# A change to a kernel

A Trainium2 kernel in raw Bass. Each change is traced through the code before it is run; then its result is given, and at the end why.

## The inputs

From the reference program:

~~~python
kernel_name = 'mk_cond_seq_d2_seqx_r4_9a159a'
~~~

The reference program's inputs, by name, type and shape:

~~~text
x: float32 [64, 64, 256]
cond_1024: float32 [64, 256]
mask_BxS_bf0: bool [64, 64]
L0_cond_Wqkv: float32 [256, 768]
L0_cond_Wproj: float32 [256, 256]
L0_cond_bproj: float32 [256]
L0_cond_W1: float32 [256, 1024]
L0_cond_b1: float32 [1024]
L0_cond_W2: float32 [1024, 256]
L0_cond_b2: float32 [256]
L0_cond_g1: float32 [256]
L0_cond_be1: float32 [256]
L0_cond_g2: float32 [256]
L0_cond_be2: float32 [256]
L0_cond_Wada: float32 [256, 1536]
L0_cond_bada: float32 [1536]
L1_cond_w_adaln1: float32 [512, 256]
L1_cond_b_adaln1: float32 [512]
L1_cond_w_adaln2: float32 [512, 256]
L1_cond_b_adaln2: float32 [512]
L1_cond_wq: float32 [256, 256]
L1_cond_bq: float32 [256]
L1_cond_wk: float32 [256, 256]
L1_cond_bk: float32 [256]
L1_cond_wv: float32 [256, 256]
L1_cond_bv: float32 [256]
L1_cond_wo: float32 [256, 256]
L1_cond_bo: float32 [256]
L1_cond_w1: float32 [1024, 256]
L1_cond_b1: float32 [1024]
L1_cond_w2: float32 [256, 1024]
L1_cond_b2: float32 [256]
~~~

## The kernel

This version passes the check below. Parts that the changes do not touch are left out, as marked.

~~~python
from contextlib import ExitStack
import numpy as np
import concourse.bass as bass
from concourse import mybir
F32 = mybir.dt.float32
BF16 = mybir.dt.bfloat16
U8 = mybir.dt.uint8
ALU = mybir.AluOpType
ACT = mybir.ActivationFunctionType
AX = mybir.AxisListType
P = 128
NSEQ, S, D = 64, 64, 256
H, HD = 16, 16
MLP = 1024
BS = 8
NB = NSEQ // BS
BT = BS * S
NT = BT // P
KT = D // P
MC = MLP // P
PAIRS = P // (2 * HD)
PP = H // 4
VW = 4 * HD + 2
# ... lines 24 to 28 left out
COLS = {}
for _name, _n in (("g1", 2), ("be1", 2), ("g2", 2), ("be2", 2), ("bada_sc_a", 2), ("bada_sh_a", 2),
                  ("bada_sc_m", 2), ("bada_sh_m", 2), ("b1_0", 8), ("sc1_1", 2), ("sh1_1", 2),
                  ("sc2_1", 2), ("sh2_1", 2), ("bq", 2), ("bk", 2), ("bv", 2), ("b1_1", 8),
# ... lines 33 to 35 left out
ROWS = ("bproj_0", "bproj_1", "b2_0", "b2_1", "bada_gt_a", "bada_gt_m")
class Step:
    def __init__(self, attn, mlp, nxt, before_attn=None, before_mlp=None, late=False):
        self.attn, self.mlp, self.nxt = attn, mlp, nxt
        self.before_attn, self.before_mlp, self.late = before_attn, before_mlp, late
def even_step(i):
    return Step((2 * i - 1, 0, i), (2 * i - 2, 1, i - 2), (2 * i, 1, i - 1), (1, i - 2), (0, i - 1))
def odd_step(i, last=False):
    nxt = (2 * i + 1, 1, i) if last else (2 * i + 1, 0, i + 1)
    return Step((2 * i, 1, i - 1), (2 * i - 1, 0, i), nxt, (0, i), (1, i - 2), late=last)
def schedule(eng, step):
    step(Step((0, 0, 0), None, (1, 0, 1)))
    step(Step((1, 0, 1), (0, 0, 0), (2, 1, 0), (0, 0), None, late=True))
# ... lines 49 to 56 left out
def wait(eng, sem, value):
    if isinstance(value, int) and value <= 0:
        return
    eng.wait_ge(sem, value)
def build(nc, a, out):
    with ExitStack() as ctx:
        def sb(name, shape, dt=F32):
            return ctx.enter_context(nc.sbuf_tensor(name, shape, dt))
        def sem(name):
            return ctx.enter_context(nc.semaphore(name))
# ... lines 67 to 70 left out
        causal = sb("causal", [P, S], BF16)
        cols = sb("cols", [P, NCOLS])
        rows = sb("rows", [P, len(ROWS), D])
        wqkv = [sb(f"wqkv{l}", [P, KT, 3 * D]) for l in range(2)]
        wproj = [sb(f"wproj{l}", [P, KT, D]) for l in range(2)]
        w1 = [sb(f"w1_{l}", [P, KT, MLP]) for l in range(2)]
        w2 = [sb(f"w2_{l}", [P, MC, D]) for l in range(2)]
        mod_mul = sb("mod_mul", [P, 2, 2, KT, NSEQ])
        mod_add = sb("mod_add", [P, 2, 2, KT, NSEQ])
# ... lines 80 to 82 left out
        condT = sb("condT", [P, KT, NSEQ])
        siluT = sb("siluT", [P, KT, NSEQ])
        col1 = sb("col1", [P, 8])
        gates = sb("gates", [NSEQ, 2, D])
# ... lines 87 to 93 left out
        xmT_a = sb("xmT_a", [P, KT, BT])
        stats_a_buf = sb("stats_a", [P, NT, 6])
# ... lines 96 to 98 left out
        qexp = sb("qexp", [P, KT, BS, PAIRS, S])
        kpar = sb("kpar", [P, KT, 2, BT])
        vals = sb("vals", [P, BS, PP, VW])
        probs = sb("probs", [P, 4, H // 2 * S])
        probsT = sb("probsT", [P, 2, H // 2 * S])
        row_max = sb("row_max", [P, 2, H // 2])
        recip = sb("recip", [P, 2, PP, 2])
        attn_n = sb("attn_n", [P, 2, PP, 2, HD])
        attnT = sb("attnT", [P, KT, BT])
        gated_a = sb("gated_a", [P, 2, D])
        pad_u8 = sb("pad_u8", [P, BT], U8)
        pad_bf = sb("pad_bf", [P, BT], BF16)
        gate_m = sb("gate_m", [P, NT, D])
        res_m = sb("res_m", [P, NT, D])
        xn_m = sb("xn_m", [P, NT, D])
        xmT_m = sb("xmT_m", [P, KT, BT])
        stats_m = sb("stats_m", [P, NT, 6])
        mv_m = sb("mv_m", [P, NT, 2])
        ve_m = sb("ve_m", [P, NT])
        rstd_m = sb("rstd_m", [P, NT])
        hid = sb("hid", [P, MC, BT])
        gated_m = sb("gated_m", [P, 2, D])
        tmp_mod = sb("tmp_mod", [P, 2, BT])
        wada = hid[:, 0:6, :].rearrange("p a b -> p (a b)").rearrange("p (k n) -> p k n", k=KT)
        wad1 = xmT_m[:, :, :].rearrange("p k n -> p (k n)").rearrange("p (k n) -> p k n", k=KT)
        wad2 = attnT[:, :, :].rearrange("p k n -> p (k n)").rearrange("p (k n) -> p k n", k=KT)
        bank_s = [ctx.enter_context(nc.psum_tensor(f"bank_s{i}", [P, 512], F32)) for i in range(2)]
# ... lines 126 to 131 stand in the diff
        wqkv_loaded, wproj_loaded, w1_loaded, w2_loaded = sems("wqkv_loaded"), sems("wproj_loaded"), sems("w1_loaded"), sems("w2_loaded")
        zeroed, setup_dve, setup_exp = sem("zeroed"), sem("setup_dve"), sem("setup_exp")
        bk_ready, pool_const = sem("bk_ready"), sem("pool_const")
        silu_ready, mods_done, gates_done, fold_done = sem("silu_ready"), sem("mods_done"), sem("gates_done"), sem("fold_done")
        tables_ready, gates_ready = sem("tables_ready"), sem("gates_ready")
        x_loaded, gate_a_loaded, gate_m_loaded = sem("x_loaded"), sem("gate_a_loaded"), sem("gate_m_loaded")
        pad_loaded, pad_ready = sem("pad_loaded"), sem("pad_ready")
        stored = sem("stored")
        stats_done_a, var_done_a, rstd_done_a, xn_done_a = sem("stats_done_a"), sem("var_done_a"), sem("rstd_done_a"), sem("xn_done_a")
        aggr_done_a = sem("aggr_done_a")
        xnT_done_a, mod_mul_a, mod_add_a = sem("xnT_done_a"), sem("mod_mul_a"), sem("mod_add_a")
        qk_done, v_done = sem("qk_done"), sem("v_done")
        q_act, q_dve, k_act, k_dve = sem("q_by_act"), sem("q_by_dve"), sem("k_by_act"), sem("k_by_dve")
        v_act, v_dve = sem("v_by_act"), sem("v_by_dve")
        scores_done, max_done, shifted, probs_ready = sem("scores_done"), sem("max_done"), sem("shifted"), sem("probs_ready")
        probsT_done, probsT_ready, pv_done, recip_done = sem("probsT_done"), sem("probsT_ready"), sem("pv_done"), sem("recip_done")
        attn_n_ready, attn_nT_done, attnT_ready = sem("attn_n_ready"), sem("attn_nT_done"), sem("attnT_ready")
# ... lines 149 to 162 left out
        def col(name, k=0):
            at = COLS[name][0] + k
            return cols[:, at:at + 1]
        def row(name):
            return rows[:, ROWS.index(name), :]
        block = ctx.enter_context(nc.Block())
        @block.sync
        def _(sp):
            def load_x(b):
                sp.dma_start(x_in[0][:, :, :], x_v[b]).then_inc(x_loaded, 16)
            def load_gate(which, dst, b, loaded):
                for s in range(2):
                    src = gate_v[which, b, s]
                    sp.dma_start(dst[s * S:(s + 1) * S, :, :], src.unsqueeze(0).to_broadcast([S, NT, D])).then_inc(loaded, 8 * 2)
            def load_pad(at):
                sp.dma_start(pad_u8[:, :], a["pad"][bass.ds(at, BT)].unsqueeze(0).to_broadcast([P, BT])).then_inc(pad_loaded, 16)
# ... lines 179 to 182 left out
            sp.dma_start(wada, a["wada"].rearrange("(k p) n -> p k n", p=P)).then_inc(wada_loaded, 16)
            sp.dma_start(wqkv[0][:, :, :], a["wqkv0"].rearrange("(k p) n -> p k n", p=P)).then_inc(wqkv_loaded[0], 16)
            sp.dma_start(identb[:, :], a["identb"]).then_inc(const_loaded, 16)
            sp.dma_start(causal[:, :], a["causal"]).then_inc(const_loaded, 16)
            sp.dma_start(rows[:, :, :], a["rows"].unsqueeze(0).to_broadcast([P, len(ROWS), D])).then_inc(rows_loaded, 16)
            sp.dma_start(wad1, a["wad1"].rearrange("(k p) n -> p k n", p=P)).then_inc(wad1_loaded, 16)
            sp.dma_start(wad2, a["wad2"].rearrange("(k p) n -> p k n", p=P)).then_inc(wad1_loaded, 16)
            for l in range(2):
                if l:
                    sp.dma_start(wqkv[l][:, :, :], a[f"wqkv{l}"].rearrange("(k p) n -> p k n", p=P)).then_inc(wqkv_loaded[l], 16)
                sp.dma_start(wproj[l][:, :, :], a[f"wproj{l}"].rearrange("(k p) n -> p k n", p=P)).then_inc(wproj_loaded[l], 16)
                sp.dma_start(w1[l][:, :, :], a[f"w1_{l}"].rearrange("(k p) n -> p k n", p=P)).then_inc(w1_loaded[l], 16)
                sp.dma_start(w2[l][:, :, :], a[f"w2_{l}"].rearrange("(k p) n -> p k n", p=P)).then_inc(w2_loaded[l], 16)
            sp.wait_ge(gates_ready, 2)
            sp.dma_start(gate_dram.rearrange("g s d -> s g d"), gates[:, :, :]).then_inc(stored, 16)
# ... lines 198 to 200 left out
            def step(st):
                if st.attn:
                    _, l, b = st.attn
                    more = not (isinstance(b, int) and b == NB - 1)
                    if st.nxt and st.nxt[1] == 1:
                        wait(sp, pad_ready, st.nxt[2])
# ... lines 207 to 209 left out
                    if st.nxt and st.nxt[1] == 1:
                        load_pad(st.nxt[2] * BT)
                if st.mlp:
                    _, lm, bm = st.mlp
                    if lm == 1:
                        wait(sp, mlp_out[1], NT * (bm + 1))
                        sp.dma_start(out_v[bm], x_out[:, :, :]).then_inc(stored, 16)
# ... lines 217 to 219 left out
                if st.mlp and lm == 0 and not (isinstance(bm, int) and bm == NB - 1):
                    wait(sp, down_gated, NT * (bm + 1))
                    load_gate(1, gate_m, bm + 1, gate_m_loaded)
            schedule(sp, step)
            sp.wait_ge(stored, 16 * (NB + 1))
        @block.tensor
        def _(pe):
            seen = set()
            def first_use(sem_, value=16):
                if sem_.name not in seen:
                    seen.add(sem_.name)
                    pe.wait_ge(sem_, value)
            def norm_transposes(which, n, xn, xn_done, done, banks, free):
                wait(pe, xn_done, NT * (n + 1))
                for k in range(KT):
                    free(k)
# ... lines 236 to 242 stand in the diff
                norm_transposes("a", n, xn_a, xn_done_a, xnT_done_a, bank_s, free)
            def transposes_m(m):
                def free(k):
                    if m_before[0] is not None:
                        lp, bp = m_before[0]
                        wait(pe, down_read[lp], NT * bp + 3 + k)
                norm_transposes("m", m, xn_m, xn_done_m, xnT_done_m, bank_l, free)
            m_before = [None]
            def qkv(n, l):
                first_use(wqkv_loaded[l])
# ... lines 253 to 290 stand in the diff
                pe.matmul(bank[:, :].rearrange("p (g k) -> p g k", k=S), identb[:, :], mask.unsqueeze(1).to_broadcast([P, H // 2, S]), start=True, stop=False)
                for j in range(KT):
                    for u in range(2):
                        pp = 2 * j + u
                        mm = pe.matmul(bank[:, pp * P:(pp + 1) * P].rearrange("p (e k) -> p e k", e=2), qexp[:, j, s, 2 * u:2 * u + 2, :].rearrange("p a q -> p (a q)"),
                                       kpar[:, j, :, s * S:(s + 1) * S], start=False, stop=(pp == PP - 1))
# ... lines 297 to 310 stand in the diff
                    if s >= 2:
                        wait(pe, proj_read[l], NT * before[2] + s // 2)
                    elif before[0] is not None:
                        wait(pe, proj_read[before[0]], NT * (before[1] + 1))
                for pp in range(PP):
                    mm = pe.matmul(bank_o[s % 2][:, pp * VW:(pp + 1) * VW], probsT[:, s % 2, pp * P:(pp + 1) * P], vals[:, s, pp, :], start=True, stop=True)
                mm.then_inc(pv_done, 1)
            def attn_transpose(n, s):
                wait(pe, attn_n_ready, 16 * n + 2 * s + 2)
                pe.transpose(bank_o[s % 2][:, OT0:OT0 + P], attn_n[:, s % 2, :, :, :].rearrange("p a e d -> p (a e d)"), ident[:, :]).then_inc(attn_nT_done, 1)
            def project(n, l, t):
                first_use(wproj_loaded[l])
                wait(pe, attnT_ready, BS * n + 2 * t + 2)
                for k in range(KT):
                    mm = pe.matmul(bank_o[0][:, 0:D], attnT[:, k, t * P:(t + 1) * P], wproj[l][:, k, :], start=(k == 0), stop=(k == KT - 1))
                mm.then_inc(proj_done, 1)
            def up(m, l, c):
                first_use(w1_loaded[l])
                if c == 0:
                    wait(pe, mod_add_m, KT * (m + 1))
                    wait(pe, mod_mul_m, KT * (m + 1))
                if c >= 2:
                    wait(pe, gelu_done, MC * m + c - 1)
# ... lines 334 to 350 stand in the diff
            for which, at in enumerate((1, 0, 4, 3)):
                for j in range(KT):
                    for k in range(KT):
                        c0 = at * D + j * P
                        o0 = (which * KT + j) * NSEQ
                        mm = pe.matmul(bank_s[0][:, o0:o0 + NSEQ], wada[:, k, c0:c0 + P], siluT[:, k, :], start=(k == 0), stop=(k == KT - 1))
# ... lines 357 to 363 stand in the diff
                w = (wad1, wad2)[which // 2]
                for j in range(KT):
                    for k in range(KT):
                        c0 = (which % 2) * D + j * P
                        o0 = (which * KT + j) * NSEQ
                        mm = pe.matmul(bank_l[0][:, o0:o0 + NSEQ], w[:, k, c0:c0 + P], condT[:, k, :], start=(k == 0), stop=(k == KT - 1))
# ... lines 370 to 376 stand in the diff
                    n, l, b = st.attn
                    before = (*(st.before_attn or (None, None)), b)
                    qkv(n, l)
                if st.mlp:
                    m, lm, bm = st.mlp
                    if isinstance(m, int) and m == 0:
                        pe.wait_ge(tables_ready, 2)
                    transposes_m(m)
                if not st.attn:
                    for c in range(MC):
                        up(m, lm, c)
                    for t in range(NT):
                        down(m, lm, bm, t)
                    return
                for s in (0, 1):
                    scores(n, l, b, s)
                if isinstance(n, int) and n == 0:
                    first_use(wproj_loaded[1])
                    for k in range(KT):
                        mm = pe.matmul(bank_l[1][:, 0:D], bv_wide[:, k, :], wproj[1][:, k, :], start=(k == 0), stop=(k == KT - 1))
                    mm.then_inc(fold_done, 1)
                if st.mlp:
                    for c in range(MC // 2):
                        up(m, lm, c)
                for g in range(1, BS // 2):
                    for s in (2 * g, 2 * g + 1):
# ... lines 403 to 444 stand in the diff
            schedule(pe, step)
        @block.vector
        def _(dve):
            def stats(n, x, arrived, st_, mv, ve, done, aggr, var, read):
                for t in range(NT):
                    arrived(t)
                    dve.bn_stats(st_[:, t, :], x[:, t, :]).then_inc(done, 1)
                wait(dve, done, NT * (n + 1))
                wait(dve, read, NT * n)
                dve.memset(carrier[:, :], 0.0)
                for t in range(NT):
                    dve.bn_aggr(mv[:, t, :], st_[:, t, :]).then_inc(aggr, 1)
                wait(dve, aggr, NT * (n + 1))
                dve.tensor_scalar(ve[:, :], mv[:, :, 1], EPS, None, ALU.add).then_inc(var, 1)
            def normalise(n, x, mv, rstd, xn, rstd_done, xnT_done, done):
                wait(dve, rstd_done, n + 1)
                wait(dve, xnT_done, KT * n)
                for t in range(NT):
                    dve.tensor_scalar(xn[:, t, :], x[:, t, :], mv[:, t, 0:1], rstd[:, t:t + 1], ALU.subtract, ALU.mult).then_inc(done, 1)
            def modulate(n, l, b, norm, banks, xmT, xnT_done, mul, add):
                for k in range(KT):
                    wait(dve, xnT_done, KT * n + k + 1)
                    if norm == 1:
                        wait(dve, up_done, MC * n)
                    else:
                        wait(dve, v_done, NT * n)
                    src = banks[k][:, :].rearrange("p (s q) -> p s q", q=S)
                    tmp = tmp_mod[:, k, :].rearrange("p (s q) -> p s q", q=S)
                    factor = mod_mul[:, l, norm, k, bass.ds(BS * b, BS)].unsqueeze(2).to_broadcast([P, BS, S])
                    dve.tensor_tensor(tmp, src, factor, ALU.mult).then_inc(mul, 1)
                for k in range(KT):
                    wait(dve, mul, KT * n + k + 1)
                    tmp = tmp_mod[:, k, :].rearrange("p (s q) -> p s q", q=S)
                    term = mod_add[:, l, norm, k, bass.ds(BS * b, BS)].unsqueeze(2).to_broadcast([P, BS, S])
                    dve.tensor_tensor(xmT[:, k, :].rearrange("p (s q) -> p s q", q=S), tmp, term, ALU.add).then_inc(add, 1)
            def stats_a(n, l, b):
                def arrived(t):
                    if l == 0:
                        wait(dve, x_loaded, 16 * (b + 1))
                    else:
                        wait(dve, mlp_out[0], NT * b + t + 1)
                stats(n, x_in[l], arrived, stats_a_buf, mv_a, ve_a, stats_done_a, aggr_done_a, var_done_a, xn_done_a)
            def normalise_a(n, l):
                normalise(n, x_in[l], mv_a, rstd_a, xn_a, rstd_done_a, xnT_done_a, xn_done_a)
            def modulate_a(n, l, b):
                modulate(n, l, b, 0, bank_s, xmT_a, xnT_done_a, mod_mul_a, mod_add_a)
            def stats_mlp(m, l, b):
                stats(m, x_attn[l], lambda t: wait(dve, attn_out[l], NT * b + t + 1), stats_m, mv_m, ve_m, stats_done_m, aggr_done_m, var_done_m, xn_done_m)
            def normalise_mlp(m, l):
                normalise(m, x_attn[l], mv_m, rstd_m, xn_m, rstd_done_m, xnT_done_m, xn_done_m)
            def queries(n, l, j):
                wait(dve, qk_done, 4 * n + 2 * j + 1)
# ... lines 497 to 503 stand in the diff
                        i = dve.tensor_scalar(dst, src, cols[r, COLS["bq"][0] + j:COLS["bq"][0] + j + 1], None, ALU.add)
                    i.then_inc(q_dve, 1)
            def keys(n, l):
# ... lines 507 to 520 stand in the diff
            def pad_mask(n, b):
                wait(dve, pad_loaded, 16 * (b + 1))
                wait(dve, scores_done, BS * n)
                dve.tensor_scalar(pad_bf[:, :], pad_u8[:, :], MASKED, None, ALU.mult).then_inc(pad_ready, 1)
            def shift(n, s):
                bank = bank_s[s % 2][:, :].rearrange("p (g k) -> p g k", k=S)
                wait(dve, scores_done, BS * n + s + 1)
                dve.tensor_reduce(row_max[:, s % 2, :], bank, AX.X, ALU.max).then_inc(max_done, 1)
                wait(dve, max_done, BS * n + s + 1)
                wait(dve, probsT_done, BS * n + s - 3)
                dve.tensor_tensor(probs[:, s % 4, :].rearrange("p (g k) -> p g k", k=S), bank, row_max[:, s % 2, :].unsqueeze(2).to_broadcast([P, H // 2, S]),
                                  ALU.subtract).then_inc(shifted, 1)
            def divide(n, s):
                bank = bank_o[s % 2][:, 0:PP * VW].rearrange("p (a w) -> p a w", a=PP)
                wait(dve, pv_done, BS * n + s + 1)
                dve.reciprocal(recip[:, s % 2, :, :], bank[:, :, 4 * HD:4 * HD + 2]).then_inc(recip_done, 1)
                wait(dve, recip_done, BS * n + s + 1)
                wait(dve, attn_nT_done, BS * n + s - 1)
                for b in range(2):
                    r = slice(b * S, (b + 1) * S)
                    src = bank[r, :, b * 2 * HD:(b + 1) * 2 * HD].rearrange("p a (e d) -> p a e d", e=2)
                    dve.tensor_tensor(attn_n[r, s % 2, :, :, :], src, recip[r, s % 2, :, :].unsqueeze(3).to_broadcast([S, PP, 2, HD]), ALU.mult).then_inc(attn_n_ready, 1)
            def add_projection(n, l, b, t):
                wait(dve, proj_done, NT * n + t + 1)
                if l == 0:
                    wait(dve, gate_a_loaded, 32 * (b + 1))
                    dve.tensor_tensor(gated_a[:, t % 2, :], bank_o[0][:, 0:D], gate_a[:, t, :], ALU.mult).then_inc(proj_gated, 1)
                    wait(dve, proj_gated, NT * b + t + 1)
                    src = gated_a[:, t % 2, :]
                else:
                    src = bank_o[0][:, 0:D]
                wait(dve, res_a_ready[l], NT * b + t + 1)
                wait(dve, res_m_ready[l], NT * b)
                dve.tensor_tensor(x_attn[l][:, t, :], src, res_a[:, t, :], ALU.add).then_inc(attn_out[l], 1)
            def add_down(m, l, b, t):
                wait(dve, down_done, NT * m + t + 1)
                if l == 0:
                    wait(dve, gate_m_loaded, 32 * (b + 1))
                    dve.tensor_tensor(gated_m[:, t % 2, :], bank_l[t % 2][:, 0:D], gate_m[:, t, :], ALU.mult).then_inc(down_gated, 1)
                    wait(dve, down_gated, NT * b + t + 1)
                    src = gated_m[:, t % 2, :]
                    wait(dve, res_a_ready[1], NT * b)
                else:
                    src = bank_l[t % 2][:, 0:D]
                    wait(dve, stored, 16 * (b + 1))
                wait(dve, res_m_ready[l], NT * b + t + 1)
                dve.tensor_tensor(mlp_dst[l][:, t, :], src, res_m[:, t, :], ALU.add).then_inc(mlp_out[l], 1)
            dve.memset(qexp[:, :, :, :, :], 0.0).then_inc(zeroed, 1)
            dve.memset(vals[:, :, :, :], 0.0).then_inc(zeroed, 1)
            dve.wait_ge(setup_exp, 1)
            dve.tensor_scalar(siluT[:, :, :], siluT[:, :, :], 1.0, None, ALU.add).then_inc(setup_dve, 1)
            dve.wait_ge(setup_dve, 1)
            dve.reciprocal(siluT[:, :, :], siluT[:, :, :]).then_inc(setup_dve, 1)
            dve.wait_ge(setup_dve, 2)
            dve.tensor_tensor(siluT[:, :, :], siluT[:, :, :], condT[:, :, :], ALU.mult).then_inc(silu_ready, 1)
            dve.wait_ge(zeroed, 2)
            for e in range(2):
                i = dve.memset(vals[e * S:(e + 1) * S, :, :, 4 * HD + e:4 * HD + e + 1], 1.0)
            i.then_inc(zeroed, 1)
            stats_a(0, 0, 0)
            normalise_a(0, 0)
            dve.wait_ge(cols_loaded, 16)
            for i, name in enumerate(("bada_sc_a", "bada_sc_m", "sc1_1", "sc2_1")):
                at = COLS[name][0]
                dve.tensor_scalar(col1[:, 2 * i:2 * i + 2], cols[:, at:at + 2], 1.0, None, ALU.add).then_inc(setup_dve, 1)
            dve.wait_ge(setup_dve, 6)
            dve.wait_ge(mods_done, 1)
            n_tab = 6
            for norm, (g, be, sh) in enumerate((("g1", "be1", "bada_sh_a"), ("g2", "be2", "bada_sh_m"))):
                for k in range(KT):
                    sc_ps = bank_s[0][:, (2 * norm * KT + k) * NSEQ:(2 * norm * KT + k + 1) * NSEQ]
                    sh_ps = bank_s[0][:, ((2 * norm + 1) * KT + k) * NSEQ:((2 * norm + 1) * KT + k + 1) * NSEQ]
                    one = col1[:, 2 * norm + k:2 * norm + k + 1]
                    dve.tensor_scalar(mod_mul[:, 0, norm, k, :], sc_ps, one, col(g, k), ALU.add, ALU.mult).then_inc(setup_dve, 1)
                    dve.tensor_scalar(tmp_mod[:, k, norm * NSEQ:(norm + 1) * NSEQ], sc_ps, one, col(be, k), ALU.add, ALU.mult).then_inc(setup_dve, 1)
                    n_tab += 2
                    dve.wait_ge(setup_dve, n_tab)
                    i = dve.scalar_tensor_tensor(out=mod_add[:, 0, norm, k, :], in0=sh_ps, scalar=col(sh, k), in1=tmp_mod[:, k, norm * NSEQ:(norm + 1) * NSEQ],
                                                 op0=ALU.add, op1=ALU.add)
            i.then_inc(tables_ready, 1)
            dve.wait_ge(tables_ready, 1)
            modulate_a(0, 0, 0)
# ... lines 603 to 609 stand in the diff
                    sc_ps = bank_l[0][:, (2 * norm * KT + k) * NSEQ:(2 * norm * KT + k + 1) * NSEQ]
                    sh_ps = bank_l[0][:, ((2 * norm + 1) * KT + k) * NSEQ:((2 * norm + 1) * KT + k + 1) * NSEQ]
                    dve.tensor_scalar(mod_mul[:, 1, norm, k, :], sc_ps, col1[:, 4 + 2 * norm + k:5 + 2 * norm + k], None, ALU.add)
                    i = dve.tensor_scalar(mod_add[:, 1, norm, k, :], sh_ps, col(sh, k), None, ALU.add)
            i.then_inc(tables_ready, 1)
            dve.wait_ge(tables_ready, 2)
            def step(st):
                if st.mlp:
                    m, lm, bm = st.mlp
                if not st.attn:
                    stats_mlp(m, lm, bm)
                    normalise_mlp(m, lm)
                    modulate(m, lm, bm, 1, bank_l, xmT_m, xnT_done_m, mod_mul_m, mod_add_m)
                    for t in range(NT):
                        add_down(m, lm, bm, t)
                    return
                n, l, b = st.attn
# ... lines 627 to 629 left out
                if st.mlp:
                    stats_mlp(m, lm, bm)
                queries(n, l, 1)
                keys(n, l)
                if st.mlp:
                    normalise_mlp(m, lm)
                for t in range(NT):
                    values(n, t)
                if st.mlp:
                    modulate(m, lm, bm, 1, bank_l, xmT_m, xnT_done_m, mod_mul_m, mod_add_m)
                shift(n, 0)
                shift(n, 1)
                if isinstance(n, int) and n == 0:
                    dve.wait_ge(fold_done, 1)
                    dve.tensor_tensor(row("bproj_1"), bank_l[1][:, 0:D], row("bproj_1"), ALU.add).then_inc(tables_ready, 1)
                for g in range(1, BS // 2):
                    shift(n, 2 * g)
                    shift(n, 2 * g + 1)
                    if g == 2 and st.nxt and not st.late:
                        stats_a(*st.nxt)
                    if g == 3 and st.nxt and not st.late:
                        normalise_a(st.nxt[0], st.nxt[1])
                    if st.mlp and g == 2:
                        add_down(m, lm, bm, 0)
                    divide(n, 2 * g - 2)
                    divide(n, 2 * g - 1)
# ... lines 656 to 671 stand in the diff
            def queries(n, l, j):
                wait(act, qk_done, 4 * n + 2 * j + 1)
                wait(act, scores_done, BS * n)
# ... lines 675 to 690 stand in the diff
            def exps(n, s):
                wait(act, shifted, BS * n + s + 1)
                act.activation(probs[:, s % 4, :], probs[:, s % 4, :], ACT.Exp, scale=SCALE).then_inc(probs_ready, 1)
            def read_probsT(n, s):
                wait(act, probsT_done, BS * n + s + 1)
                wait(act, pv_done, BS * n + s - 1)
                act.activation(probsT[:, s % 2, :], bank_t[s % 2][:, :], ACT.Copy).then_inc(probsT_ready, 1)
            def read_attnT(n, s):
                wait(act, attn_nT_done, BS * n + s + 1)
                if s == 0:
                    wait(act, proj_done, NT * n)
                act.activation(attnT[:, :, s * S:(s + 1) * S], bank_o[s % 2][:, OT0:OT0 + P].rearrange("p (k q) -> p k q", k=KT), ACT.Copy).then_inc(attnT_ready, 1)
            def gelu(m, l, c):
                wait(act, up_done, MC * m + c + 1)
                if c == 0:
                    wait(act, down_done, NT * m)
                act.activation(hid[:, c, :], bank_l[c % 2][:, :], ACT.Gelu, bias=col(f"b1_{l}", c)).then_inc(gelu_done, 1)
            act.wait_ge(cond_loaded, 16)
            act.activation(siluT[:, :, :], condT[:, :, :], ACT.Exp, scale=-1.0).then_inc(setup_exp, 1)
            act.wait_ge(cols_loaded, 16)
            for e, name in enumerate(("even", "odd")):
                act.activation(bk_par[:, e:e + 1], col("bk"), ACT.Identity, scale=col(name)).then_inc(bk_ready, 1)
            act.wait_ge(bk_ready, 2)
            act.wait_ge(zeroed, 3)
            def step(st):
                if st.mlp:
                    m, lm, bm = st.mlp
                if not st.attn:
                    for c in range(MC):
                        gelu(m, lm, c)
                    return
                n, l, b = st.attn
                queries(n, l, 0)
                keys(n, l)
# ... lines 725 to 735 stand in the diff
                    exps(n, 2 * g)
                    exps(n, 2 * g + 1)
                    if st.mlp and g == 1:
                        for c in (4, 5, 6):
                            gelu(m, lm, c)
                    read_attnT(n, 2 * g - 2)
                    read_attnT(n, 2 * g - 1)
                    if st.mlp and g == 1:
                        gelu(m, lm, 7)
                read_probsT(n, 6)
                read_probsT(n, 7)
                read_attnT(n, 6)
                read_attnT(n, 7)
            schedule(act, step)
        @block.gpsimd
        def _(pool):
# ... lines 752 to 755 left out
            def residual(l, b, kind, before):
                x, res, gate, loaded, ready, gated, bias = (
# ... lines 758 to 761 left out
                if l == 0:
                    wait(pool, loaded, 32 * (b + 1))
                    for t in range(NT):
                        pool.tensor_tensor(res[:, t, :], gate[:, t, :], bias, ALU.mult).then_inc(gated, 1)
# ... lines 766 to 768 left out
                elif kind == "a":
# ... lines 770 to 772 left out
                for t in range(NT):
                    pool.tensor_tensor(res[:, t, :], x[:, t, :], res[:, t, :] if l == 0 else bias, ALU.add).then_inc(ready[l], 1)
# ... lines 775 to 778 left out
            def step(st):
                if st.mlp:
                    m, lm, bm = st.mlp
                    rstd(m, ve_m, rstd_m, var_done_m, xn_done_m, rstd_done_m)
                if st.attn:
                    if isinstance(st.attn[0], int) and st.attn[0] == 2:
                        pool.wait_ge(tables_ready, 3)
                    residual(st.attn[1], st.attn[2], "a", st.before_attn)
                if st.mlp:
                    residual(lm, bm, "m", st.before_mlp)
                if st.nxt:
                    rstd(st.nxt[0], ve_a, rstd_a, var_done_a, xn_done_a, rstd_done_a)
# ... lines 791 to 793 left out
def by_pair_parity(w):
    w = np.asarray(w)
    return w.reshape(PP, 2, 2 * HD, -1).transpose(1, 0, 2, 3).reshape(w.shape)
def kernel(**inputs):
# ... lines 798 to 805 left out
    vectors = {
# ... lines 807 to 809 left out
        "bq": L1["bq"], "bk": L1["bk"], "bv": by_pair_parity(L1["bv"]), "b1_1": L1["b1"],
# ... lines 811 to 813 left out
    q, k = np.arange(P)[:, None] % S, np.arange(S)[None, :]
    arrays = {
        "x": v["x"].reshape(NSEQ * S, D),
# ... lines 817 to 819 left out
        "rows": np.stack([L0["bproj"], L1["bo"], L0["b2"], L1["b2"], bada[2], bada[5]]),
# ... lines 821 to 823 left out
        "wada": L0["Wada"],
# ... lines 825 to 828 left out
        "w2_0": L0["W2"], "w2_1": L1["w2"].T,
# ... lines 830 to 833 left out
    out = nc.dram_tensor("out", (NSEQ * S, D), F32, kind="ExternalOutput").ap()
    build(nc, aps, out)
    r = run_bass_kernel_spmd(nc, [{f"in_{k_}": x for k_, x in arrays.items()}], core_ids=[0])
    return r.results[0]["out"].reshape(NSEQ, S, D)
~~~

## The check

Each version is built for the chip and then run in the instruction-level simulator with its race detector on. The run must end, and the outputs must be finite and agree with the reference within bounds. A version can fail by a data race, a semaphore race, a deadlock, NaN or inf, wrong values, a read of memory that it has not written, or a refusal by the build. The simulator fills memory that was never written with NaN and refuses most reads of bytes that still belong to an earlier tile.

## Change 1, to the kernel above

~~~diff
--- before.py
+++ after.py
@@ -126,6 +126,8 @@
         bank_t = [ctx.enter_context(nc.psum_tensor(f"bank_t{i}", [P, 512], F32)) for i in range(2)]
         bank_o = [ctx.enter_context(nc.psum_tensor(f"bank_o{i}", [P, 512], F32)) for i in range(2)]
         bank_l = [ctx.enter_context(nc.psum_tensor(f"bank_l{i}", [P, 512], F32)) for i in range(2)]
+        q_bank, k_bank = (bank_t[0], bank_s[0]), (bank_t[1], bank_s[1])
+        v_at = (bank_o[1][:, 0:D], bank_o[1][:, D:2 * D], bank_t[0][:, 0:D], bank_t[1][:, 0:D])
         gate_dram = nc.dram_tensor("gate_table", [2, NSEQ, D], F32, kind="Internal").ap()
         const_loaded, cond_loaded, cols_loaded = sem("const_loaded"), sem("cond_loaded"), sem("cols_loaded")
         rows_loaded, wada_loaded, wad1_loaded = sem("rows_loaded"), sem("wada_loaded"), sem("wad1_loaded")
@@ -236,7 +238,7 @@
                     for t in range(NT):
                         mm = pe.transpose(banks[k][:, t * P:(t + 1) * P], xn[:, t, k * P:(k + 1) * P], ident[:, :])
                     mm.then_inc(done, 1)
-            def transposes_a(n, l, b, after_step=None):
+            def transposes_a(n, after_step=None):
                 def free(k):
                     if after_step is not None:
                         wait(pe, shifted, BS * after_step + 7 + k)
@@ -253,38 +255,29 @@
                 wait(pe, mod_add_a, KT * (n + 1))
                 wait(pe, mod_mul_a, KT * (n + 1))
                 for j in range(KT):
-                    for c in range(2):
-                        if j == 1 and c == 0:
-                            wait(pe, q_act, 4 * n + 2)
-                            wait(pe, q_dve, 4 * n + 2)
-                        if j == 1 and c == 1:
-                            wait(pe, k_act, 2 * n + 2)
+                    for c, bank in enumerate((q_bank[j], k_bank[j])):
                         for k in range(KT):
                             at = c * D + j * P
-                            mm = pe.matmul(bank_s[c][:, :], wqkv[l][:, k, at:at + P], xmT_a[:, k, :], start=(k == 0), stop=(k == KT - 1))
+                            mm = pe.matmul(bank[:, :], wqkv[l][:, k, at:at + P], xmT_a[:, k, :], start=(k == 0), stop=(k == KT - 1))
                         mm.then_inc(qk_done, 1)
                 for t in range(NT):
-                    if t == 0:
-                        wait(pe, q_act, 4 * n + 4)
-                        wait(pe, q_dve, 4 * n + 4)
-                    elif t == 1:
-                        wait(pe, k_dve, 2 * n + 2)
-                    else:
-                        wait(pe, v_act, 8 * n + 2 * (t - 1))
-                        wait(pe, v_dve, 8 * n + 2 * (t - 1))
+                    if t == 2:
+                        wait(pe, q_act, 4 * n + 2)
+                        wait(pe, q_dve, 4 * n + 2)
+                    if t == 3:
+                        wait(pe, k_act, 2 * n + 2)
                     for k in range(KT):
-                        mm = pe.matmul(bank_s[t % 2][:, 0:D], xmT_a[:, k, t * P:(t + 1) * P], wqkv[l][:, k, 2 * D:3 * D], start=(k == 0), stop=(k == KT - 1))
+                        mm = pe.matmul(v_at[t], xmT_a[:, k, t * P:(t + 1) * P], wqkv[l][:, k, 2 * D:3 * D], start=(k == 0), stop=(k == KT - 1))
                     mm.then_inc(v_done, 1)
             def scores(n, l, b, s):
                 if s == 0:
                     if l == 1:
                         wait(pe, pad_ready, b + 1)
                     wait(pe, q_act, 4 * n + 4)
+                    wait(pe, q_dve, 4 * n + 4)
+                    wait(pe, k_act, 2 * n + 2)
                     wait(pe, k_dve, 2 * n + 2)
-                if s < 2:
-                    wait(pe, v_act, 8 * n + 6 + 2 * s)
-                    wait(pe, v_dve, 8 * n + 6 + 2 * s)
-                else:
+                if s >= 2:
                     wait(pe, shifted, BS * n + s - 1)
                 bank = bank_s[s % 2]
                 mask = causal[:, :] if l == 0 else pad_bf[:, s * S:(s + 1) * S]
@@ -297,14 +290,17 @@
                 mm.then_inc(scores_done, 1)
             def probs_transposes(n, s):
                 wait(pe, probs_ready, BS * n + s + 1)
-                wait(pe, probsT_ready, BS * n + s - 1)
+                if s < 2:
+                    wait(pe, v_act, 8 * n + 6 + 2 * s)
+                    wait(pe, v_dve, 8 * n + 6 + 2 * s)
+                else:
+                    wait(pe, probsT_ready, BS * n + s - 1)
                 for pp in range(PP):
                     mm = pe.transpose(bank_t[s % 2][:, pp * P:(pp + 1) * P], probs[:, s % 4, pp * P:(pp + 1) * P], ident[:, :])
                 mm.then_inc(probsT_done, 1)
             def pv(n, l, s, before):
-                if s == 0:
-                    wait(pe, v_act, 8 * n + 8)
-                    wait(pe, v_dve, 8 * n + 8)
+                if isinstance(n, int) and n == 0 and s == 0:
+                    pe.wait_ge(gates_ready, 2)
                 wait(pe, probsT_ready, BS * n + s + 1)
                 wait(pe, attnT_ready, BS * n + s - 1)
                 if s % 2 == 0:
@@ -334,17 +330,16 @@
                 for k in range(KT):
                     mm = pe.matmul(bank_l[c % 2][:, :], w1[l][:, k, c * P:(c + 1) * P], xmT_m[:, k, :], start=(k == 0), stop=(k == KT - 1))
                 mm.then_inc(up_done, 1)
-            def down(m, l, b, t, halves=(0, 1)):
+            def down(m, l, b, t, first=0, end=MC):
                 first_use(w2_loaded[l])
-                if 0 in halves:
+                if first == 0:
                     if t < 2:
                         wait(pe, gelu_done, MC * (m + 1))
                     else:
                         wait(pe, down_read[l], NT * b + t - 1)
-                for half in halves:
-                    for c in range(half * MC // 2, (half + 1) * MC // 2):
-                        mm = pe.matmul(bank_l[t % 2][:, 0:D], hid[:, c, t * P:(t + 1) * P], w2[l][:, c, :], start=(c == 0), stop=(c == MC - 1))
-                if 1 in halves:
+                for c in range(first, end):
+                    mm = pe.matmul(bank_l[t % 2][:, 0:D], hid[:, c, t * P:(t + 1) * P], w2[l][:, c, :], start=(c == 0), stop=(c == MC - 1))
+                if end == MC:
                     mm.then_inc(down_done, 1)
             pe.wait_ge(silu_ready, 1)
             pe.wait_ge(wada_loaded, 16)
@@ -357,7 +352,7 @@
             mm.then_inc(mods_done, 1)
             for g, at in enumerate((2, 5)):
                 for k in range(KT):
-                    mm = pe.matmul(bank_t[0][0:NSEQ, g * D:(g + 1) * D], siluT[:, k, :], wada[:, k, at * D:(at + 1) * D], start=(k == 0), stop=(k == KT - 1))
+                    mm = pe.matmul(bank_o[0][0:NSEQ, g * D:(g + 1) * D], siluT[:, k, :], wada[:, k, at * D:(at + 1) * D], start=(k == 0), stop=(k == KT - 1))
             mm.then_inc(gates_done, 1)
             pe.wait_ge(wad1_loaded, 32)
             for which in range(4):
@@ -370,7 +365,7 @@
             mm.then_inc(mods_done, 1)
             pe.wait_ge(const_loaded, 48)
             pe.wait_ge(tables_ready, 1)
-            transposes_a(0, 0, 0)
+            transposes_a(0)
             def step(st):
                 m_before[0] = st.before_mlp
                 if st.attn:
@@ -403,42 +398,45 @@
                         scores(n, l, b, s)
                     for s in (2 * g - 2, 2 * g - 1):
                         probs_transposes(n, s)
-                    if st.mlp:
-                        if g == 1:
-                            up(m, lm, 4)
-                            up(m, lm, 5)
-                        else:
-                            down(m, lm, bm, 2 * g - 4, (0, 1) if g == 2 else (0,))
+                    if st.mlp and g == 1:
+                        up(m, lm, 4)
+                        up(m, lm, 5)
+                    elif st.mlp:
+                        down(m, lm, bm, 0 if g == 2 else 2, 0, MC if g == 2 else 4)
                     for s in (2 * g - 2, 2 * g - 1):
                         pv(n, l, s, before)
-                    if st.mlp:
-                        if g == 1:
-                            up(m, lm, 6)
-                        elif g == 2:
-                            down(m, lm, bm, 1, (0,))
-                        else:
-                            down(m, lm, bm, 2, (1,))
+                    if st.mlp and g == 1:
+                        up(m, lm, 6)
+                    elif st.mlp and g == 2:
+                        down(m, lm, bm, 1, 0, 4)
+                    elif st.mlp:
+                        down(m, lm, bm, 2, 4, 6)
                     for s in (2 * g - 2, 2 * g - 1):
                         attn_transpose(n, s)
-                    if st.mlp:
-                        if g == 1:
-                            up(m, lm, 7)
-                        elif g == 2:
-                            down(m, lm, bm, 1, (1,))
+                    if st.mlp and g == 1:
+                        up(m, lm, 7)
+                    elif st.mlp and g == 2:
+                        down(m, lm, bm, 1, 4, MC)
+                    elif st.mlp:
+                        down(m, lm, bm, 2, 6, MC)
                     project(n, l, g - 1)
                 for s in (6, 7):
                     probs_transposes(n, s)
-                if st.mlp:
-                    down(m, lm, bm, 3, (0,))
+                if st.nxt and not st.late:
+                    transposes_a(st.nxt[0], after_step=n)
+                if st.mlp:
+                    down(m, lm, bm, 3, 0, 4)
                 for s in (6, 7):
                     pv(n, l, s, before)
                 if st.mlp:
-                    down(m, lm, bm, 3, (1,))
-                if st.nxt:
-                    transposes_a(st.nxt[0], st.nxt[1], st.nxt[2], after_step=n)
+                    down(m, lm, bm, 3, 4, MC if st.late else 6)
                 for s in (6, 7):
                     attn_transpose(n, s)
+                if st.mlp and not st.late:
+                    down(m, lm, bm, 3, 6, MC)
                 project(n, l, 3)
+                if st.nxt and st.late:
+                    transposes_a(st.nxt[0], after_step=n)
             bv_wide = cols[:, COLS["bv"][0]:COLS["bv"][0] + KT].unsqueeze(2).to_broadcast([P, KT, P])
             pe.wait_ge(cols_loaded, 16)
             pe.wait_ge(zeroed, 3)
@@ -497,7 +495,7 @@
                 wait(dve, scores_done, BS * n)
                 for pr in (2, 3):
                     r = slice(32 * pr, 32 * pr + 32)
-                    dst, src = qexp[r, j, :, pr, :], bank_s[0][r, :].rearrange("p (s q) -> p s q", q=S)
+                    dst, src = qexp[r, j, :, pr, :], q_bank[j][r, :].rearrange("p (s q) -> p s q", q=S)
                     if l == 0:
                         i = dve.tensor_copy(dst, src)
                     else:
@@ -507,14 +505,14 @@
                 wait(dve, qk_done, 4 * n + 4)
                 for e, name in enumerate(("even", "odd")):
                     if l == 0:
-                        i = dve.tensor_scalar(kpar[:, 1, e, :], bank_s[1][:, :], col(name), None, ALU.mult)
+                        i = dve.tensor_scalar(kpar[:, 1, e, :], k_bank[1][:, :], col(name), None, ALU.mult)
                     else:
-                        i = dve.tensor_scalar(kpar[:, 1, e, :], bank_s[1][:, :], col("bk", 1), col(name), ALU.add, ALU.mult)
+                        i = dve.tensor_scalar(kpar[:, 1, e, :], k_bank[1][:, :], col("bk", 1), col(name), ALU.add, ALU.mult)
                     i.then_inc(k_dve, 1)
             def values(n, t):
                 wait(dve, v_done, NT * n + t + 1)
                 wait(dve, pv_done, BS * n)
-                src = bank_s[t % 2][S:2 * S, 0:D].rearrange("p (a b e d) -> p a b e d", a=PP, b=2, e=2)
+                src = v_at[t][S:2 * S, :].rearrange("p (a b e d) -> p a b e d", a=PP, b=2, e=2)
                 for e in range(2):
                     dst = vals[e * S:(e + 1) * S, 2 * t + 1, :, 0:4 * HD].rearrange("p a (b e d) -> p a b e d", b=2, e=2)
                     dve.tensor_copy(dst[:, :, :, e, :], src[:, :, :, e, :]).then_inc(v_dve, 1)
@@ -603,7 +601,7 @@
             dve.wait_ge(gates_done, 1)
             dve.wait_ge(rows_loaded, 16)
             for g, name in enumerate(("bada_gt_a", "bada_gt_m")):
-                dve.tensor_tensor(gates[:, g, :], bank_t[0][0:NSEQ, g * D:(g + 1) * D], rows[0:NSEQ, ROWS.index(name), :], ALU.add).then_inc(gates_ready, 1)
+                dve.tensor_tensor(gates[:, g, :], bank_o[0][0:NSEQ, g * D:(g + 1) * D], rows[0:NSEQ, ROWS.index(name), :], ALU.add).then_inc(gates_ready, 1)
             dve.wait_ge(mods_done, 2)
             for norm, sh in enumerate(("sh1_1", "sh2_1")):
                 for k in range(KT):
@@ -656,16 +654,18 @@
                     if st.mlp and g >= 2:
                         add_down(m, lm, bm, g - 1)
                     add_projection(n, l, b, g - 1)
+                if st.nxt and not st.late:
+                    modulate_a(*st.nxt)
                 divide(n, 6)
                 divide(n, 7)
                 if st.mlp:
                     add_down(m, lm, bm, 3)
-                if st.nxt:
-                    if st.late:
-                        stats_a(*st.nxt)
-                        normalise_a(st.nxt[0], st.nxt[1])
+                if st.late:
+                    stats_a(*st.nxt)
+                    normalise_a(st.nxt[0], st.nxt[1])
+                add_projection(n, l, b, 3)
+                if st.late:
                     modulate_a(*st.nxt)
-                add_projection(n, l, b, 3)
             schedule(dve, step)
         @block.scalar
         def _(act):
@@ -675,16 +675,16 @@
                 for pr in (0, 1):
                     r = slice(32 * pr, 32 * pr + 32)
                     bias = 0.0 if l == 0 else cols[r, COLS["bq"][0] + j:COLS["bq"][0] + j + 1]
-                    act.activation(qexp[r, j, :, pr, :], bank_s[0][r, :].rearrange("p (s q) -> p s q", q=S), ACT.Identity, bias=bias).then_inc(q_act, 1)
+                    act.activation(qexp[r, j, :, pr, :], q_bank[j][r, :].rearrange("p (s q) -> p s q", q=S), ACT.Identity, bias=bias).then_inc(q_act, 1)
             def keys(n, l):
                 wait(act, qk_done, 4 * n + 2)
                 for e, name in enumerate(("even", "odd")):
                     bias = 0.0 if l == 0 else bk_par[:, e:e + 1]
-                    act.activation(kpar[:, 0, e, :], bank_s[1][:, :], ACT.Identity, bias=bias, scale=col(name)).then_inc(k_act, 1)
+                    act.activation(kpar[:, 0, e, :], k_bank[0][:, :], ACT.Identity, bias=bias, scale=col(name)).then_inc(k_act, 1)
             def values(n, t):
                 wait(act, v_done, NT * n + t + 1)
                 wait(act, pv_done, BS * n)
-                src = bank_s[t % 2][0:S, 0:D].rearrange("p (a b e d) -> p a b e d", a=PP, b=2, e=2)
+                src = v_at[t][0:S, :].rearrange("p (a b e d) -> p a b e d", a=PP, b=2, e=2)
                 for e in range(2):
                     dst = vals[e * S:(e + 1) * S, 2 * t, :, 0:4 * HD].rearrange("p a (b e d) -> p a b e d", b=2, e=2)
                     act.activation(dst[:, :, :, e, :], src[:, :, :, e, :], ACT.Copy).then_inc(v_act, 1)
@@ -725,11 +725,11 @@
                 queries(n, l, 1)
                 for t in range(NT):
                     values(n, t)
+                if st.mlp:
+                    for c in range(MC // 2):
+                        gelu(m, lm, c)
                 exps(n, 0)
                 exps(n, 1)
-                if st.mlp:
-                    for c in range(MC // 2):
-                        gelu(m, lm, c)
                 for g in range(1, BS // 2):
                     read_probsT(n, 2 * g - 2)
                     read_probsT(n, 2 * g - 1)
~~~

### Trace

1. The hunks in order.
- H1: adds `q_bank` = (`bank_t[0]`, `bank_s[0]`), `k_bank` = (`bank_t[1]`, `bank_s[1]`), `v_at` = (`bank_o[1]` columns 0:256, `bank_o[1]` columns 256:512, `bank_t[0]` 0:256, `bank_t[1]` 0:256).
- H2: `transposes_a` loses two arguments.
- H3: `qkv` writes the new banks and drops the j==1, t==0 and t==1 waits. t==2 waits on `q_act`/`q_dve`, t==3 on `k_act`. `scores` gains `q_dve`, `k_act` waits and loses the `v_act`/`v_dve` waits.
- H4: `probs_transposes` s<2 waits on `v_act`/`v_dve`. `pv` loses them and gains `gates_ready` 2.
- H5: `down` takes a chunk range.
- H6: the gate matmuls move to `bank_o[0]`.
- H7: call `transposes_a(0)`.
- H8: PE step reordered, `transposes_a` early or last.
- H9, H10: DVE `queries`, `keys`, `values` read the new banks.
- H11: DVE reads the gates from `bank_o[0]`.
- H12: DVE tail reordered, `modulate_a` ahead of `divide(n, 6)`.
- H13: ACT readers move to the new banks.
- H14: `gelu` 0..3 ahead of `exps(n, 0)`.

2. H1 and H3, the value matmuls. `v_at[0]` and `v_at[1]` are both in `bank_o[1]`, 1024 bytes each of one 2 KiB bank. Each matmul has output partitions 0..127, since `xmT_a[:, k, t * P:(t + 1) * P]` is 128 wide. Run n=0 on PE:
- t=0: no wait, two matmuls into columns 0:256, and the second carries `then_inc(v_done, 1)`, so `v_done` = 1.
- t=1: neither `if t == 2` nor `if t == 3` applies. Two matmuls into columns 256:512 follow at once, and `v_done` = 2.
- t=2: waits for `q_act` ≥ 2 and `q_dve` ≥ 2, then writes `bank_t[0]`.
- t=3: waits for `k_act` ≥ 2, then writes `bank_t[1]`.

3. The readers of `v_at[0]`. ACT `values(0, 0)` has `wait(act, v_done, NT * n + t + 1)`, value 1, and `wait(act, pv_done, BS * n)`, value 0 and skipped. It reads `v_at[0][0:S, :]`, quadrants 0 and 1 of `bank_o[1]`. DVE `values(0, 0)` has the same two waits and reads partitions 64..127, quadrants 2 and 3. ACT and DVE are apart by quadrant.

Is either read ordered against the t=1 matmuls, which write all four quadrants of the same bank? The earlier waits on ACT in the step are `qk_done` ≥ 1, 2, 3 and `scores_done` 0. On DVE they are `qk_done` up to 4. All of these are raised before t=0 and say nothing of t=1. At n=0 there is no MLP work (`Step((0, 0, 0), None, (1, 0, 1))`), so no other wait comes between. PE does not wait on `v_act` or `v_dve` before t=1. The old code put t=1 in the other bank, `bank_s[1]`.

The Trainium skill, PSUM — Partial Sum Buffer, states that two engines on one bank and quadrant collide even at disjoint columns, and that guarding must go by bank and quadrant rather than by address. The read after `v_done` = 1 and the t=1 write are such a pair with no semaphore between them: a PSUM bank conflict.

4. Accumulation in that shared bank. The t=1 matmul with `start=(k == 0)` clears the written-bits of the whole bank. The t=0 group ended before it, and the same page states that matmuls complete in program order and that only bits are cleared. The t=0 values survive.

5. H3, q and k at n=0. `qkv(0, 0)` waits for `mod_add_a` ≥ 2 and `mod_mul_a` ≥ 2, so `modulate_a` has finished reading `bank_s[0]` and `bank_s[1]`. The order is q0→`bank_t[0]` (`qk_done` 1), k0→`bank_t[1]` (2), q1→`bank_s[0]` (3), k1→`bank_s[1]` (4). The readers wait for `4 * n + 2 * j + 1`, `4 * n + 2` and `4 * n + 4`, which match. Four distinct banks make the dropped j==1 waits unnecessary. t=2 overwrites `bank_t[0]` after both q0 readers (2 increments each), t=3 overwrites `bank_t[1]` after `k_act` 2. The DVE call `queries(n, l, 0)` would lie in lines 627 to 629, which are left out. These accesses come before step 3 and show no fault.

6. H3, reuse of `bank_t` at n≥1. The last readers are `read_probsT(n-1, 6)` and `(n-1, 7)`. `pv(n-1, l, 7)` waited for `probsT_ready` ≥ 8n, and PE issues `qkv(n)` after that wait. Closed.

7. H3, reuse of `bank_o[1]` at n≥1. The last readers are `divide(n-1, 7)` and `read_attnT(n-1, 7)`. `attn_transpose` waited for `attn_n_ready` ≥ 16(n-1)+16, and `project(n-1, l, 3)` waited for `attnT_ready` ≥ 8(n-1)+8. Both come before `qkv(n)` on PE.

8. H3 and H4, `scores` and `pv`. `scores` s=0 writes `bank_s[0]` after `q_act`, `q_dve` ≥ 4n+4, and `k_dve` ≥ 2n+2 frees `bank_s[1]` for s=1. `probs_transposes` s=0 waits for 8n+6, which covers values t=0..2 and so `bank_t[0]`. s=1 waits for 8n+8 and frees `bank_t[1]`. Both precede `pv` s=0 on PE, so `vals` is complete and `bank_o[1]` is read out before `pv` s=1 writes it. The dropped `probsT_ready` wait for s<2 is covered by step 6.

9. H5 and H8, `down` ranges. t=0 runs 0..8. t=1 runs 0..4, 4..8. t=2 runs 0..4, 4..6, 6..8. t=3 runs 0..4, 4..6, 6..8, or 0..4, 4..8 when late. Each t increments `down_done` once. t=2 and t=3 use `bank_l[0]` and `bank_l[1]`, and no other `start` lands in an open group. DVE `add_down(…, 2)` at g=3 waits for `down_done` NT·m+3, which PE raises before `project(n, l, 2)` without needing later DVE work.

10. H6 and H11, the gates. `bank_o[0]` is written in setup, read after `gates_done` 1, and first rewritten by `pv` n=0, s=0 behind `pe.wait_ge(gates_ready, 2)`. The two gate groups run one after the other. Closed by that wait.

11. H8 and H12, early transposes. Not late: PE runs `transposes_a(nxt)` after `probs_transposes` 6, 7. It needs `xn_done_a` from `normalise_a` at g=3 and `shifted` ≥ 8n+7+k, both earlier on DVE than `modulate_a`. `modulate_a` waits for `xnT_done_a` and for `v_done` ≥ NT·(n+1), already reached. `divide(n, 6)` follows and `pv` 6 does not need it. Late: DVE runs `normalise_a`, `add_projection(3)`, `modulate_a`, while PE runs `project(3)` then `transposes_a`. No cycle shows. The rest of `free` for bank_s beyond the printed lines and `schedule` lines 49 to 56 are left out.

12. H14. `gelu` c=0..3 waits for `up_done`. PE issues `up` 0..3 after `scores` 0, 1, which need only the q and k increments that come earlier on ACT. `up` c≥2 waits on `gelu_done`, and `up` c=0 waits on the DVE `modulate`, which precedes `shift(n, 0)`. Nothing in the chain needs `exps`, so no deadlock.

13. Weighing. One fault stands: ACT and DVE read `bank_o[1]` after `v_done` ≥ 1 while the t=1 matmuls into the same bank and quadrants are unordered with them, from n=0 on. The bytes are disjoint, so the outcome depends on the check treating the bank as the unit, and its description lists PSUM bank conflicts. If the readers run late the values stay right, but the order is missing on every schedule. The forecast is a data race in the first `qkv`.

Verdict before the run: it fails with a data race (chance of passing: 22 in 100).

### Result

The version failed with a data race.

~~~text
PsumBankConflict: PSUM bank conflict (core 0): DVE READ(bank_o1) and the earlier PE WRITE(bank_o1) both use PSUM bank 5, partitions 64-95, and nothing orders them: the earlier instruction is PE instruction #56 and engine DVE is only synchronized with PE instructions through #54.
Prior Instruction I-228 :  PE Matmult out=[dt.float32@bank_o1_set+256:[[512, 128], [1, 256]]] in=[dt.float32@wqkv0_set+1280:[[1536, 128], [1, 256]], dt.float32@xmT_a_set+640:[[1024, 128], [1, 128]]] start_tensor_calc=False stop_tensor_calc=True tile_size=(128, 128) tile_position=(0, 0)  update:S[v_done]++1
Current Instruction I-2737 : DVE TensorCopy wait:S[v_done]>=1 out=[dt.float32@vals_set+264:[[2112, 64], [66, 4], [32, 2], [1, 16]]] in=[dt.float32@bank_o1_set+32768:[[512, 64], [32, 8], [1, 16]]]  update:S[v_by_dve]++1
~~~

## Trying a fix

Step 3 found this fault: PE #56 is the closing t=1 matmul at `bank_o1_set+256`, while DVE's t=0 read at `bank_o1_set+32768` waits only for `v_done` ≥ 1, so it knows PE through #54. ACT's read needs the same cure.

~~~diff
--- before.py
+++ after.py
@@ -511,5 +511,5 @@
                     i.then_inc(k_dve, 1)
             def values(n, t):
-                wait(dve, v_done, NT * n + t + 1)
+                wait(dve, v_done, NT * n + max(t, 1) + 1)
                 wait(dve, pv_done, BS * n)
                 src = v_at[t][S:2 * S, :].rearrange("p (a b e d) -> p a b e d", a=PP, b=2, e=2)
@@ -683,5 +683,5 @@
                     act.activation(kpar[:, 0, e, :], k_bank[0][:, :], ACT.Identity, bias=bias, scale=col(name)).then_inc(k_act, 1)
             def values(n, t):
-                wait(act, v_done, NT * n + t + 1)
+                wait(act, v_done, NT * n + max(t, 1) + 1)
                 wait(act, pv_done, BS * n)
                 src = v_at[t][0:S, :].rearrange("p (a b e d) -> p a b e d", a=PP, b=2, e=2)
~~~

Both readers of `v_at[0]` now wait for `v_done` ≥ 4n+2, after both writes to `bank_o[1]`. PE reaches t=1 without a further wait, so no cycle appears. ACT and DVE stay in different quadrants, and PE rewrites the bank only behind `v_act` and `v_dve` at 8n+8. The v counts for t=1 to 3 are unchanged. The remaining risk is a second fault in the reordered tail or the left-out lines. Chance of passing: 88 in 100.

The patched version passed the check.

The pass confirms that ordering the t=0 reads after the t=1 writes removes the conflict, in the simulator only, since the patched version was not run on a chip. The patch cures the fault and keeps the new banks. It gives up the overlap of the t=0 reads with the t=1 matmuls, which one shared bank rules out. The DVE and ACT edits ran together, so neither is proven alone. No other printed place needs the same repair.

## Why change 1 failed

The Trainium skill, PSUM — Partial Sum Buffer, requires a semaphore between two engines on one bank and quadrant, whatever the columns. Before the change, `bank_s[t % 2]` put t=0 and t=1 in different banks, and t=2 waited for `v_act` and `v_dve` before it reused the first. On a chip, by that page, reads that overlap the writes would mostly return wrong data, and the run would end with status 1004.

The trace in hindsight. Two side remarks are false, and neither changed the forecast. Step 13 says that the description of the check lists PSUM bank conflicts, but the printed list names a data race and no bank conflict. Step 11 calls a rest of `free` left out, but the `free` of `transposes_a` is printed whole: its body stands in the diff, and the next printed line is the `norm_transposes` call. Step 12 also gives the waits of `scores` incompletely: they include `q_dve` and `k_dve`, and in layer 1 `pad_ready`, all of which DVE raises.

Step 3 decided it. The message names the DVE pair of that step and not the ACT pair, whose wait the patched version changes in the same way. The result settles the doubt of step 13: the check treats bank and quadrant as the unit, although the bytes are disjoint. Step 5 left the DVE `queries(n, l, 0)` call to unprinted lines, and step 11 left `schedule` lines 49 to 56 open. The patched version keeps those parts unchanged, and the simulator found no fault there.

To carry over. When a change packs two matmul outputs into one PSUM bank and they touch the same 32-partition quadrant, check that each reader of the first there waits for the semaphore count of the later matmul, or that the later matmul waits for the reader. Different columns do not remove the need.
